# A change to a kernel

A Trainium2 kernel in raw Bass. Each change is traced through the code before it is run; then its result is given, and at the end why.

## The inputs

From the reference program:

~~~python
kernel_name = 'mk_gnn_preln_d4_gnn_r8_3c9b1d'
~~~

The reference program's inputs, by name, type and shape:

~~~text
x: float32 [6250, 128]
src: int32 [100000]
dst: int32 [100000]
edge_type_2: int32 [100000]
edge_weight1: float32 [100000, 1]
L0_gnn_Wn: float32 [128, 128]
L0_gnn_bn: float32 [128]
L0_gnn_WQ: float32 [4, 128, 128]
L0_gnn_bQ: float32 [4, 128]
L0_gnn_WK: float32 [4, 128, 128]
L0_gnn_bK: float32 [4, 128]
L0_gnn_WV: float32 [4, 128, 128]
L0_gnn_bV: float32 [4, 128]
L0_gnn_WO: float32 [4, 128, 128]
L0_gnn_bO: float32 [4, 128]
L0_gnn_ln_g: float32 [4, 128]
L0_gnn_ln_b: float32 [4, 128]
L0_gnn_Wout: float32 [128, 128]
L0_gnn_bout: float32 [128]
L1_gnn_Wk: float32 [128, 128]
L1_gnn_bk: float32 [128]
L1_gnn_Wq: float32 [128, 128]
L1_gnn_bq: float32 [128]
L1_gnn_Wv: float32 [128, 128]
L1_gnn_bv: float32 [128]
L1_gnn_a_rel: float32 [2, 8, 16, 16]
L1_gnn_m_rel: float32 [2, 8, 16, 16]
L1_gnn_p_rel: float32 [2, 8]
L1_gnn_Wa: float32 [128, 128]
L1_gnn_ba: float32 [128]
L1_gnn_skip: float32 []
L2_gnn_W: float32 [256, 128]
L2_gnn_b: float32 [128]
L3_gnn_W: float32 [128, 128]
L3_gnn_b: float32 [128]
~~~

## The kernel

This version passes the check below. Parts that the changes do not touch are left out, as marked.

~~~python
from contextlib import ExitStack
import numpy as np
import concourse.bass as bass
from concourse import mybir
F32 = mybir.dt.float32
BF16 = mybir.dt.bfloat16
I32 = mybir.dt.int32
F16 = mybir.dt.float16
ALU = mybir.AluOpType
ACT = mybir.ActivationFunctionType
AX = mybir.AxisListType
RMAX = bass.bass_isa.ReduceOp.max
P = 128
# ... lines 14 to 16 left out
NPAD = T * P
# ... lines 18 to 21 left out
ECOL = NCH + 4 * CH
# ... lines 23 to 56 left out
def ds(a, n):
    return bass.ds(a, n)
# ... lines 59 to 67 left out
    def wait(self, back=0):
        self.engine.wait_ge(self.sem, self.first + (self.n - back))
# ... lines 70 to 80 left out
def buf(nc, ctx, name, shape, dtype=F32):
    return ctx.enter_context(nc.sbuf_tensor(fresh(nc, name), shape, dtype))
# ... lines 83 to 87 left out
    k.ident = buf(nc, c, "ident", [P, P])
# ... lines 89 to 93 left out
    k.after = buf(nc, p, "after", [P, P])
# ... lines 95 to 117 left out
def edge_layout(nc, c, k, so, src, dst, kind, weight):
# ... lines 119 to 123 left out
    with ExitStack() as s:
        m = open_stage(nc, s, ["blank", "loaded", "converted"])
        raw = {n: buf(nc, s, f"{n}_raw", [P, ECOL], I32) for n in ("src", "dst", "kind")}
# ... lines 127 to 131 left out
        with nc.Block() as block:
            @block.gpsimd
            def _(pool):
                for n in ("src", "dst", "kind"):
                    pool.memset(raw[n][:], -1).then_inc(m["blank"], 1)
# ... lines 137 to 169 left out
                own = Steps(dve, m["own"])
# ... lines 171 to 184 left out
def histogram(nc, k, oh, deg, so, src, dst, weight):
    with ExitStack() as s:
# ... lines 187 to 189 left out
        with nc.Block() as block:
# ... lines 191 to 194 left out
            def _(act):
                act.wait_ge(m["background"], 1)
                for t in range(DENSE):
                    act.dma_start(k.masks_d[t * P * NPAD:(t + 1) * P * NPAD].rearrange("(p a c) r -> p a (c r)", p=P, c=NPAD // 4),
                                  k.unmasked[:].unsqueeze(1).to_broadcast([P, 4, NPAD // 4])).then_inc(k.cleared["masks"], 16)
# ... lines 200 to 219 left out
            def _(pe):
                pe.wait_ge(m["zeroed"], 1)
                pe.matmul(count[:, 0:T], zero[:], zero[:, 0:T], start=True, stop=True, skip_group_check=True)
                with pe.Fori(0, NCH // (2 * CH)) as i:
                    for q in range(2):
                        pe.wait_ge(m["hot"], i * 2 + (q + 1))
                        for c in range(CH):
                            mm = pe.matmul(count[:, 0:T], oh[q][:, 0:P, c], oh[q][:, P:P + T, c], start=False, stop=True,
                                           skip_group_check=True)
                        mm.then_inc(m["hot_used"], 1)
                pe.matmul(count[:, 0:T], zero[:], zero[:, 0:T], start=False, stop=True, skip_group_check=True).then_inc(m["summed"], 1)
# ... lines 231 to 235 left out
def order_nodes(nc, k, fill, empty, pieces_d, deg, place, words_d, resets_d, sched, perm, deg_p, runs, dn):
    with ExitStack() as s:
# ... lines 238 to 264 left out
        base = buf(nc, s, "base", [P, T])
# ... lines 266 to 271 left out
        before = buf(nc, s, "map_before", [T, WORDS], BF16)
# ... lines 273 to 297 left out
        with nc.Block() as block:
# ... lines 299 to 310 left out
            def _(dve):
                own = Steps(dve, m["own"])
# ... lines 313 to 404 left out
                dve.sem_inc(m["marked"], 1)
# ... lines 406 to 489 left out
            def _(pe):
# ... lines 491 to 504 left out
                pe.transpose(turned_ps[0:T, 0:P], deg_p[:], k.ident[:]).then_inc(m["turned"], 1)
# ... lines 506 to 508 left out
                pe.matmul(cum_ps[0:1, 2, 0:T], most[:], k.ident[0:T, 0:T], start=True, stop=True).then_inc(m["blocks_summed"], 1)
                pe.wait_ge(m["marked"], 1)
# ... lines 511 to 541 left out
def lay_runs(nc, k, runs, list_d, x_d, w_d, b_d, table_d):
    with ExitStack() as s:
# ... lines 544 to 560 left out
        at = [buf(nc, s, f"em_at{g}", [P, GT, P]) for g in range(2)]
# ... lines 562 to 570 left out
        with nc.Block() as block:
# ... lines 572 to 581 left out
                own = Steps(dve, m["own"])
# ... lines 583 to 625 left out
            def _(sp):
                sp.dma_start(w[:], w_d).then_inc(m["given"], 16)
                sp.dma_start(b[:], b_d).then_inc(m["given"], 16)
                for g in range(NGT):
# ... lines 630 to 632 left out
                    if g == NGT - 1:
                        sp.wait_ge(m["padded"], 2)
                        sp.dma_start(x[g % 3][0:LAST, GT - 1, :], x_d[(T - 1) * P:N]).then_inc(loaded[g], 16)
                    sp.dma_start(x[g % 3][:, 0:t1 - g * GT, :], x_d[g * GT * P:t1 * P].rearrange("(t p) c -> p t c", p=P)).then_inc(loaded[g], 16)
# ... lines 637 to 641 left out
            def _(act):
                act.wait_ge(m["padded"], 1)
                for i in range(NGT + 3):
# ... lines 645 to 657 left out
                    if 2 <= i <= NGT + 1:
# ... lines 659 to 662 left out
                        act.copy(at[g % 2][:], turned_ps[g % 2][:, 0:GT, :]).then_inc(m["turned"], 1)
# ... lines 664 to 701 left out
def place_edges(nc, k, key_f, oh, place, records, ell_d, plan):
    G2 = 2 * CH
    HC = CH // 2
    with ExitStack() as s:
# ... lines 706 to 733 left out
        def at(column):
            return nc.s_assert_within(first + column, 0, ECOL - CH, skip_runtime_bounds_check_because=
                                      "the first column is over zero only where a single step is run")
        with nc.Block() as block:
            @block.vector
            def _(dve):
# ... lines 740 to 756 left out
                ranks(Steps(dve, m["own"]), 0)
                with dve.Fori(0, steps) as i:
                    for q in range(2):
                        own = Steps(dve, m["own"], i * (2 * PER) + (q * PER + CH))
# ... lines 761 to 768 left out
                        one_hots(dve, k, oh[q], at(i * G2 + (q + 2) * CH)).then_inc(m["hot"], 1)
# ... lines 770 to 786 left out
                        dve.tensor_copy(rec[q][:], records[:, ds(at((i * 2 + q) * CH), CH), :]).then_inc(m["addressed"], 1)
            @block.tensor
            def _(pe):
# ... lines 790 to 809 left out
                with pe.Fori(0, steps) as i:
                    for q in range(2):
                        g = i * 2 + (q + 1)
                        for c in range(CH):
# ... lines 814 to 816 left out
                            pe.matmul(ps_cnt[:, 0:T], oh[q][:, 0:P, c], oh[q][:, P:P + T, c], start=False, stop=True,
                                      skip_group_check=True).then_inc(m["added"], 1)
# ... lines 819 to 885 left out
NEAR = 12
# ... lines 887 to 892 left out
THIRDS = 3
# ... lines 894 to 898 left out
SC = 16
# ... lines 900 to 929 left out
    so.base = buf(nc, c, "sort_base", [ROWS2, 1])
# ... lines 931 to 971 left out
                own = Steps(dve, m["own"])
# ... lines 973 to 997 left out
def place_rest(nc, k, so, sched, chunks):
    with ExitStack() as s:
# ... lines 1000 to 1004 left out
        with nc.Block() as block:
            @block.tensor
            def _(pe):
                pe.matmul(turned[0:1, 0, 0:ROWS2], so.base[:], k.ident[0:ROWS2, 0:ROWS2], start=True, stop=True)
                pe.matmul(turned[0:1, 1, 0:ROWS2], so.most[:], k.ident[0:ROWS2, 0:ROWS2], start=True, stop=True).then_inc(m["turned"], 1)
            @block.vector
            def _(dve):
                own = Steps(dve, m["own"])
# ... lines 1013 to 1045 left out
        at = buf(nc, s, "rest_at", [P, T])
# ... lines 1047 to 1052 left out
        with nc.Block() as block:
            @block.vector
            def _(dve):
                dve.memset(blank[:], 0.0).then_inc(m["set"], 1)
                dve.memset(seen[:], 0.0)
                dve.sem_inc(m["own"], 1)
                PER = 7
                with dve.Fori(0, steps) as i:
                    own = Steps(dve, m["own"], i * PER + 1)
# ... lines 1062 to 1079 left out
                    dve.wait_ge(m["scattered"], i * 32 + 32)
# ... lines 1081 to 1099 left out
            def _(pool):
                pool.dma_start(so.list_d[0:P], so.lane[:]).then_inc(m["scattered"], 32)
                pool.wait_ge(m["scattered"], 32)
                pool.wait_ge(m["set"], 2)
                with pool.Fori(0, steps) as i:
                    pool.wait_ge(m["addressed"], i * 3 + 3)
                    pool.sem_inc(m["passed"], 1)
                    for r in range(2):
                        pool.indirect_dma_start(so.list_d, bass.IndirectOffsetOnAxis(idx[:, r:r + 1], 0), rec[:, r:r + 1], None
                                                ).then_inc(m["scattered"], 16)
                ended = pool.value_load(plan[0:1, 1:2], min_val=1, max_val=SORTED)
                pool.wait_ge(m["scattered"], ended * 32 + 32)
        close_stage(nc, m)
def near_edges(nc, k, so, chunks, sweeps):
    with ExitStack() as s:
# ... lines 1115 to 1166 left out
                    own = Steps(dve, m["own"])
# ... lines 1168 to 1205 left out
        with nc.Block() as block:
            @block.tensor
            def _(pe):
                pe.matmul(left_ps[0:1, 0:T], left[:, 0:1], k.ident[0:T, 0:T], start=True, stop=True).then_inc(m["turned"], 1)
            @block.vector
            def _(dve):
                own = Steps(dve, m["own"])
# ... lines 1213 to 1223 left out
def tile_pass(nc, k, mode, table_d, so, chunks, sweeps, rows_d, residual_d=None):
    weigh = mode == "weigh"
    with ExitStack() as s:
# ... lines 1227 to 1297 left out
        with nc.Fori(0, turns) as e, nc.Fori(0, again) as again_i:
            with nc.Block() as block:
# ... lines 1300 to 1354 left out
                    own = Steps(dve, m["own"])
# ... lines 1356 to 1521 left out
                def _(pe):
# ... lines 1523 to 1544 left out
                    def second(g):
                        pe.wait_ge(m["turned"], turn_no[g, 1])
                        for j in range(late_tiles(g).stop - late_tiles(g).start):
                            mm = pe.matmul(new[:, j, :], turned[1][:, j, :], (k.w22 if weigh else k.w3)[:], start=False, stop=True,
                                           skip_group_check=True)
                        mm.then_inc(m["multiplied"], 1)
                    def gather(t):
                        for i in range(HOTS):
# ... lines 1553 to 1555 left out
                            for c in (2 * i, 2 * i + 1):
                                h, at = c // (NEAR // THIRDS), c % (NEAR // THIRDS) * P
# ... lines 1558 to 1594 left out
def edge_pass(nc, k, mode, table_d, table_rows, width, list_d, words_d, resets_d, sched, fetch=None, sort=None, room=None, dn=None):
    B = PAIRS
    R = 1 if mode == "attend" else 16
    HW = 8 * (D_HEAD + 1)
    W = {"attend": P + 1, "heads": R * (D_HEAD + 1)}[mode]
    gw = {"attend": P + 1, "heads": 2 * P}[mode]
    ends = "summed" if mode == "attend" else "block_summed"
    with ExitStack() as s:
# ... lines 1603 to 1618 left out
        if mode == "heads":
# ... lines 1620 to 1623 left out
            kept = buf(nc, s, "kept", [P, W])
# ... lines 1625 to 1629 left out
        RS = R * (S + 2)
# ... lines 1631 to 1640 left out
        if mode == "attend":
# ... lines 1642 to 1653 left out
            sum_ps = psum(nc, s, "dense_sums", [P, 512], F32)
# ... lines 1655 to 1658 left out
        if sort is not None:
# ... lines 1660 to 1667 left out
            at = to_tile[:].rearrange("p c r t -> p (c r t)")[:, 0:T * SC].rearrange("p (t c) -> p t c", c=SC)
# ... lines 1669 to 1702 left out
        with nc.Fori(0, epochs) as e:
# ... lines 1704 to 1715 left out
            with nc.Block() as block:
# ... lines 1717 to 1740 left out
                def _(pool):
                    def body(i, sorting, d, part):
                        for q in range(2):
# ... lines 1744 to 1747 left out
                            for j in range(S):
# ... lines 1749 to 1754 left out
                                if sorting and (q, j) == (1, 3):
                                    pool.wait_ge(m["evicted"], i + 1)
                                    pool.sem_inc(m["passed"], 1)
                                    pool.indirect_dma_start(so.list_d, bass.IndirectOffsetOnAxis(so.idx[:], 0), so.stretch[:], None
                                                            ).then_inc(m["scattered"], 16)
                    if sort is not None:
                        pool.dma_start(so.list_d[0:P], so.lane[:]).then_inc(m["scattered"], 16)
                    turns(pool, body)
                    if sort is not None:
                        pool.wait_ge(m["scattered"], 16 * TURNS + 16)
                @block.tensor
                def _(pe):
                    def clear(q):
                        if mode == "attend":
                            return pe.matmul(total[:, q], k.ident_bf[:], nothing[:].unsqueeze(1).to_broadcast([P, 3, W]), start=True, stop=True,
                                             skip_group_check=True)
# ... lines 1771 to 1785 left out
                    def place(i):
# ... lines 1787 to 1790 left out
                        pe.matmul(count_ps, totals[:].rearrange("p r t -> p (r t)"), so.one_bf[:], start=True, stop=True,
                                  skip_group_check=True).then_inc(m["placed"], 1)
# ... lines 1793 to 1814 left out
                    def turn_queries(i):
                        pe.wait_ge(m["asked"], i + 1)
                        pe.wait_ge(m["power_t"], i * (2 * UNITS) + 1)
                        pe.transpose(power_ps[:, 0:P], asked[:], k.ident[:]).then_inc(m["asked_ps"], 1)
# ... lines 1819 to 1964 left out
                def _(dve):
# ... lines 1966 to 2003 left out
                    def add_dense(i, u):
# ... lines 2005 to 2007 left out
                        if u == 0:
                            dve.tensor_copy(dense[:], sum_ps[:, 0:P + 1]).then_inc(m["dense_taken"], 1)
# ... lines 2010 to 2033 left out
                    def sort_step(own, i, turn, column, step):
# ... lines 2035 to 2056 left out
                        if step == 5:
                            dve.wait_ge(m["before"], i + 1)
                            own(dve.tensor_tensor(at[:], before_ps.unsqueeze(2).to_broadcast([P, T, SC]), seen[:], ALU.add))
                            dve.wait_ge(m["scattered"], i * 16 + 16)
# ... lines 2061 to 2066 left out
                        if step == 6:
                            own.wait()
                            for ts in (slice(0, T // 2), slice(T // 2, T)):
                                own(dve.tensor_tensor(at[:, ts], at[:, ts], hot[:, ts], ALU.mult))
                        if step == 8:
                            own.wait()
                            own(dve.tensor_reduce(rank[:], at[:].rearrange("p t c -> p c t"), AX.X, ALU.add))
# ... lines 2074 to 2084 left out
                    def body(i, sorting, d, part):
                        for q in range(2):
                            own = Steps(dve, m["own"], i * (2 * PER + 1) + q * PER)
# ... lines 2088 to 2134 left out
                            marks = resets[q][:] if mode == "attend" else aside[:, 0:RS]
                            own(dve.tensor_tensor_scan(flat[1], marks, flat[0], 0.0, ALU.max, ALU.min))
                            own.wait()
                            own(dve.tensor_tensor_scan(flat[1][:, RS - 2::-1], marks[:, RS - 1:0:-1], flat[1][:, RS - 2::-1], 0.0, ALU.max, ALU.min))
# ... lines 2139 to 2176 left out
                    own = Steps(dve, m["own"], ended * (2 * PER + 1))
# ... lines 2178 to 2184 left out
            if fetch is not None:
                nc.sync.wait_ge(m["fetched"], 16 * FETCHED[fetch[2]])
# ... lines 2187 to 2196 left out
def scatter_rows(pool, k, m, done, rows, table_d):
    for t in range(T):
        if t % GT == 0:
            pool.wait_ge(done, t // GT + 1)
        pool.indirect_dma_start(table_d, bass.IndirectOffsetOnAxis(k.perm[:, t:t + 1], 0), rows[:, t, :], None).then_inc(m["scattered"], 16)
    pool.wait_ge(m["scattered"], 16 * T)
# ... lines 2203 to 2211 left out
    own = Steps(dve, m["split"], first)
# ... lines 2213 to 2222 left out
def linear(nc, k, prepare, weights, finish, bias, width=P, names=(), per_prepare=0, per_finish=0, extra=None,
# ... lines 2224 to 2227 left out
    with ExitStack() as s:
        m = open_stage(nc, s, ["own", "split", "prepared", "turned_ps", "turned", "multiplied", "taken", "to_act", "from_act",
                               "scattered", "laid_out", *names])
        b = Bag()
        b.a = [buf(nc, s, f"lin_a{r}", [P, GT, P]) for r in range(n)]
        b.at = [buf(nc, s, f"lin_at{r}", [P, GT, P]) for r in range(n)]
# ... lines 2234 to 2244 left out
        with nc.Block() as block:
            @block.vector
            def _(dve):
                own = Steps(dve, m["own"])
# ... lines 2249 to 2280 left out
            def _(pe):
                def turn(g, r):
                    for j in range(GT):
                        mm = pe.transpose(turned_ps[:, j, :], b.a[r][:, j, :], k.ident[:])
                    mm.then_inc(m["turned_ps"], 1)
                def multiply(g):
                    for j0 in range(0, GT, per_bank):
                        j1 = min(j0 + per_bank, GT)
                        for r in range(3):
                            pe.matmul(b.out[:, j0:j1, 0:width], k.ones_bf[:],
                                      parts[:, r, :].unsqueeze(1).to_broadcast([1, j1 - j0, width]), start=(r == 0), stop=False,
                                      skip_group_check=True)
                        for j in range(j0, j1):
                            for r in range(n):
                                mm = pe.matmul(b.out[:, j, 0:width], b.at[r][:, j, :], weights[r], start=False,
                                               stop=(r == n - 1), skip_group_check=True)
# ... lines 2297 to 2308 left out
            def _(act):
                act.sem_inc(m["taken"], 1)
                def turned(g):
                    for r in range(n):
                        act.wait_ge(m["turned_ps"], g * n + (r + 1))
                        act.copy(b.at[r][:], turned_ps[:, 0:GT, :]).then_inc(m["turned"], 1)
# ... lines 2315 to 2362 left out
            @block.sync
            def _(sp):
                for out, src in pairs:
                    sp.dma_start(out, src).then_inc(m["loaded"], 16)
                sp.wait_ge(m["loaded"], 16 * len(pairs))
        close_stage(nc, m)
# ... lines 2369 to 2376 stand in the diff
    def matrix(n, j):
        return I[f"L0_gnn_{n}"][ds(j, 1)].rearrange("a i j -> (a i) j")
    def column(n, j):
        return I[f"L0_gnn_{n}"][ds(j, 1)].rearrange("a (p n) -> (a p) n", n=1)
# ... lines 2381 to 2387 stand in the diff
        act.dma_start(k.w1[:], I["L0_gnn_Wout"]).then_inc(m["fetched"], 16)
        act.dma_start(k.b1[:], row(I["L0_gnn_bout"])).then_inc(m["fetched"], 16)
        return
    act.dma_start(k.raw["WQ"][:], matrix("WQ", l + 1)).then_inc(m["fetched"], 16)
# ... lines 2392 to 2406 stand in the diff
        den = buf(nc, s, "lt_den", [P, T])
        share = buf(nc, s, "lt_share", [P, T])
        early = buf(nc, s, "lt_early", [P, 1])
        a = [buf(nc, s, f"lt_a{r}", [P, GB, P]) for r in range(2)]
        at = [buf(nc, s, f"lt_at{r}", [P, GB, P]) for r in range(2)]
        z = [buf(nc, s, f"lt_z{r}", [P, GB, P]) for r in range(2)]
        ht = [buf(nc, s, f"lt_ht{r}", [P, GB, P]) for r in range(2)]
        stats = buf(nc, s, "lt_stats", [P, GB, 6])
        mv = [buf(nc, s, f"lt_mv{r}", [P, GB, 2]) for r in range(2)]
        root = [buf(nc, s, f"lt_root{r}", [P, GB]) for r in range(2)]
        rstd = [buf(nc, s, f"lt_rstd{r}", [P, GB]) for r in range(2)]
        nb = [buf(nc, s, f"lt_nb{r}", [P, GB]) for r in range(2)]
        w_ps = psum(nc, s, "lt_w", [P, 4, P], F32)
        made_ps = psum(nc, s, "lt_made", [P, 4, P], F32)
        turned_ps = psum(nc, s, "lt_turned", [P, GB, P], F32)
        sum_ps = [psum(nc, s, f"lt_sum{r}", [P, GB, P], F32) for r in range(2)]
        rows_ps = psum(nc, s, "lt_rows", [P, GB, P], F32)
        next_ps = rows_ps
        out_ps = psum(nc, s, "lt_out", [P, GB, P if last else 256], F32)
        w2 = k.w1 if last else wz
# ... lines 2427 to 2439 stand in the diff
                        pe.wait_ge(m["raw"], 4)
                        both = next_ps[:].rearrange("p a b -> p (a b)")
                        pe.matmul(both[:, 0:P + 1], wt["WQ"][:, 0:P], wt["WK"][:], start=True, stop=True)
                        pe.matmul(both[0:1, 2 * P:3 * P + 1], k.bq[:], wt["WK"][:], start=True, stop=True).then_inc(m["made_ps"], 1)
                def spread_bias():
                    if not last:
                        pe.wait_ge(m["made"], 3)
                    b_row = k.b1[:] if last else bz[:]
                    pe.matmul(made_ps[:].rearrange("p a b -> p (a b)")[:, P:P + W2], k.ones[0:1, :], b_row, start=True, stop=True
                              ).then_inc(m["spread_ps"], 1)
                for i in range(NGB + 4):
                    if i < NGB:
# ... lines 2452 to 2454 left out
                            pe.wait_ge(m["turned"], g)
                        for j, t in enumerate(group_tiles(g)):
                            mm = pe.transpose(turned_ps[:, j, :], a[g % 2][:, j, :], k.ident[:])
                        mm.then_inc(m["turned_ps"], 1)
                    if 0 <= i - 1 < NGB:
                        g = i - 1
# ... lines 2461 to 2474 stand in the diff
                        if g == 1:
                            spread_bias()
                    if 0 <= i - 3 < NGB:
                        g = i - 3
                        pe.wait_ge(m["stored"], g + 1)
                        if g:
                            pe.wait_ge(m["rows"], g)
                        elif not last:
                            pe.wait_ge(m["made"], 3)
                        for j, t in enumerate(group_tiles(g)):
                            mm = pe.transpose(rows_ps[:, j, :], k.h[:, t, :], k.ident[:])
                        mm.then_inc(m["rows_ps"], 1)
                    if 0 <= i - 4 < NGB:
# ... lines 2488 to 2491 left out
                        for j, t in enumerate(group_tiles(g)):
# ... lines 2493 to 2495 left out
            def _(act):
                def weigh(g):
                    if g >= 2:
                        act.wait_ge(m["turned_ps"], g - 1)
                    for j, t in enumerate(group_tiles(g)):
# ... lines 2501 to 2505 left out
                for i in range(NGB + 4):
                    if 0 <= i - 2 < NGB:
# ... lines 2508 to 2510 left out
                    if i < NGB:
                        g = i
                        n = len(group_tiles(g))
# ... lines 2514 to 2516 left out
                        act.copy(at[g % 2][:, 0:n], turned_ps[:, 0:n]).then_inc(m["turned"], 1)
                    if i + 1 < NGB:
                        weigh(i + 1)
                    if 0 <= i - 2 < NGB:
# ... lines 2521 to 2524 left out
                        for j, t in enumerate(group_tiles(g)):
                            ins = act.activation(z[g % 2][:, j, :], sum_ps[g % 2][:, j, :], ACT.Identity, bias=nb[g % 2][:, j:j + 1],
                                                 scale=rstd[g % 2][:, j:j + 1])
                        ins.then_inc(m["normed"], 1)
                    if 0 <= i - 3 < NGB:
                        g = i - 3
                        n = len(group_tiles(g))
# ... lines 2532 to 2536 left out
            def _(dve):
                own = Steps(dve, m["own"])
                own(dve.tensor_scalar(den[:], k.acc[:, 0:T, P:P + 1].rearrange("p t a -> p (t a)"), 0.5, None, ALU.max))
                for r in range(2):
                    own(dve.memset(mv[r][:], 1.0))
                if not last:
                    own(dve.tensor_copy(wt["WK"][:, P:P + 1], k.bk[:]))
                own.wait()
# ... lines 2545 to 2551 stand in the diff
                    dve.tensor_copy(wt[n][:, 0:P], w_ps[:, r + 1, :]).then_inc(m["raw"], 1)
                def next_weights():
                    if not last:
                        scale = 1.0 / float(np.sqrt(P))
                        both = next_ps[:].rearrange("p a b -> p (a b)")
# ... lines 2557 to 2562 left out
                for i in range(NGB + 4):
                    if 0 <= i - 2 < NGB:
# ... lines 2565 to 2572 left out
                    if 0 <= i - 1 < NGB:
                        g = i - 1
                        n = len(group_tiles(g))
                        dve.wait_ge(m["summed_ps"], g + 1)
                        for j in range(n):
                            own(dve.bn_stats(stats[:, j, :], sum_ps[g % 2][:, j, :]))
# ... lines 2579 to 2588 left out
                    if 0 <= i - 2 < NGB:
                        g = i - 2
                        n = len(group_tiles(g))
                        mine = k.h[:, g * GB:g * GB + n, :]
# ... lines 2593 to 2597 left out
                    if 0 <= i - 4 < NGB:
                        g = i - 4
                        n = len(group_tiles(g))
# ... lines 2601 to 2603 left out
                        if last:
                            dve.wait_ge(m[f"kept{g}"], 16 * n)
                            mine = k.x[:, g * GB:g * GB + n, :]
                            own(dve.tensor_tensor(mine, mine, bias[:].unsqueeze(1).to_broadcast([P, n, P]), ALU.add))
                            own.wait()
                            dve.tensor_tensor(mine, mine, out_ps[:, 0:n, :], ALU.add).then_inc(m["out_taken"], 1)
                        else:
                            dve.tensor_tensor(k.q[:, g * GB:g * GB + n, :], out_ps[:, 0:n, 0:W2],
                                              bias[:].unsqueeze(1).to_broadcast([P, n, W2]), ALU.add).then_inc(m["out_taken"], 1)
# ... lines 2613 to 2624 stand in the diff
                        pool.indirect_dma_start(k.table_d, bass.IndirectOffsetOnAxis(k.perm[:, t:t + 1], 0), k.h[:, t, :], None
                                                ).then_inc(m["scattered"], 16)
                    pool.wait_ge(m["scattered"], 16 * T)
        close_stage(nc, m)
def norm_rows(nc, k, rows_d, table_d):
    with ExitStack() as s:
# ... lines 2631 to 2651 left out
                own = Steps(dve, m["own"])
# ... lines 2653 to 2686 left out
def heads_weights(nc, k, I):
    with ExitStack() as s:
# ... lines 2689 to 2694 left out
        bv = buf(nc, s, "hw_bv", [P, 1])
# ... lines 2696 to 2701 left out
        with nc.Block() as block:
# ... lines 2703 to 2706 left out
            def _(sp):
                sp.wait_ge(m["blank"], 1)
                for r in range(2):
                    for h in range(8):
                        d = slice(h * D_HEAD, (h + 1) * D_HEAD)
                        sp.dma_start(mix[d, 2 * r, d], I["L1_gnn_a_rel"][r, h]).then_inc(m["loaded"], 16)
                sp.dma_start(pr[:].rearrange("p r h -> p (r h)"),
                             I["L1_gnn_p_rel"].rearrange("r h -> (r h)").partition_broadcast(P)).then_inc(m["loaded"], 16)
                for o, n in ((wk[:], "Wk"), (wv[:], "Wv"), (k.w1[:], "Wq")):
                    sp.dma_start(o, I[f"L1_gnn_{n}"]).then_inc(m["loaded"], 16)
                for o, n in ((bk[:], "bk"), (bv[:], "bv")):
                    sp.dma_start(o, I[f"L1_gnn_{n}"].rearrange("(p n) -> p n", n=1), allow_slow_non_contiguous=True
                                 ).then_inc(m["loaded"], 16)
                sp.dma_start(k.b1[:], row(I["L1_gnn_bq"])).then_inc(m["loaded"], 16)
                sp.wait_ge(m["loaded"], 16 * 39)
            @block.scalar
            def _(act):
                act.wait_ge(m["blank"], 1)
                for r in range(2):
                    for h in range(8):
                        d = slice(h * D_HEAD, (h + 1) * D_HEAD)
                        act.dma_start(mix[d, 2 * r + 1, d], I["L1_gnn_m_rel"][r, h]).then_inc(m["loaded"], 16)
# ... lines 2729 to 2744 left out
            def _(pe):
                pe.wait_ge(m["loaded"], 16 * 39)
                pe.transpose(ps[:, 0, :], wk[:], k.ident[:])
                pe.transpose(ps[:, 1, :], wv[:], k.ident[:]).then_inc(m["turned_ps"], 1)
                pe.wait_ge(m["turned"], 2)
                pe.wait_ge(m["scaled"], 3)
                for c in range(4):
                    wt, bc = ((wkt, bk), (wvt, bv))[c % 2]
# ... lines 2753 to 2757 left out
def heads_project(nc, k):
    with ExitStack() as s:
        m = open_stage(nc, s, ["own", "to_act", "from_act", "prepared", "turned_ps", "turned", "multiplied", "taken", "kv_ps",
                               "kv_taken", "biased_ps", "biased"]
                       + [f"scattered{j}" for j in range(GT)])
        scattered = [m[f"scattered{j}"] for j in range(GT)]
        b = Bag()
        b.a = [buf(nc, s, "hp_a", [P, GT, P])]
        at = buf(nc, s, "hp_at", [P, GT, P])
# ... lines 2767 to 2777 left out
        with nc.Block() as block:
            @block.vector
            def _(dve):
                own = Steps(dve, m["own"])
# ... lines 2782 to 2794 left out
                def pairs(g, first=False):
                    for j in range(GT):
                        dve.wait_ge(m["kv_ps"], g * GT + (j + 1))
                        if not first:
                            dve.wait_ge(scattered[j], g * 16)
# ... lines 2800 to 2812 left out
            def _(pe):
# ... lines 2814 to 2818 left out
                with pe.Fori(0, NGT) as g:
                    pe.wait_ge(m["prepared"], g + 1)
                    for j in range(GT):
                        mm = pe.transpose(turned_ps[:, j, :], b.a[0][:, j, :], k.ident[:])
# ... lines 2823 to 2825 left out
                    for j in range(GT):
                        mm = pe.matmul(q_ps[:, j, :], at[:, j, :], k.w1[:], start=True, stop=True)
                    mm.then_inc(m["multiplied"], 1)
                    for j in range(GT):
                        pe.wait_ge(m["kv_taken"], g * GT + (j + 5 if j < GT - KVB else j + KVB))
                        pe.matmul(kv_ps[:, j % KVB, :], at[:, j, :], k.wkv[:], start=True, stop=True).then_inc(m["kv_ps"], 1)
            @block.scalar
            def _(act):
                part = norm_act(k, lambda b: b.a[0])
                def turned(g):
                    act.wait_ge(m["turned_ps"], g + 1)
                    act.copy(at[:], turned_ps[:, 0:GT, :]).then_inc(m["turned"], 1)
# ... lines 2838 to 2843 left out
            def _(pool):
                for t in range(T):
                    pool.wait_ge(m["kv_taken"], GT + t + 1)
                    pool.indirect_dma_start(k.pairs_d.rearrange("(n r) c -> n (r c)", r=2), bass.IndirectOffsetOnAxis(k.perm[:, t:t + 1], 0),
                                            kv[:, t % GT, :], None).then_inc(scattered[t % GT], 16)
                for j in range(GT):
                    pool.wait_ge(scattered[j], 16 * NGT)
# ... lines 2851 to 2878 left out
def take_nodes(nc, k, I, deg, dn, list_d):
    with ExitStack() as s:
        m = open_stage(nc, s, ["loaded", "turned", "split0", "split1", "gated", "powered", "own", "given", "weights_ps", "weights",
                               "made_ps", "made", "biased_ps", "biased", "turned_ps", "rows_turned", "multiplied", "taken",
                               "marked", "marks_ps", "marks", "laid", "cleared", "listed", "counted", "logs", "numbered", "addressed",
                               "scat0", "scat1"] + [f"got{g}" for g in range(NGT)])
        got = [m[f"got{g}"] for g in range(NGT)]
        raw = buf(nc, s, "late_raw", [P, P])
# ... lines 2887 to 2895 left out
        at = [buf(nc, s, f"pr_at{r}", [P, GT, P]) for r in range(2)]
# ... lines 2897 to 2919 left out
        with nc.Block() as block:
            @block.gpsimd
            def _(pool):
# ... lines 2923 to 2927 left out
                pool.iota(lane_at[:], [[0, 1]], base=0, channel_multiplier=NPAD, allow_small_or_imprecise_dtypes=True).then_inc(m["numbered"], 1)
# ... lines 2929 to 2947 left out
            def _(sp):
                sp.dma_start(dmeta[:].rearrange("p (g s) r -> p g (s r)", s=S), list_d[0:DCOLS // S].rearrange("g p r -> p g r")
                             ).then_inc(m["listed"], 16)
                for out_, src in ((w["WQ"][:], I["L0_gnn_WQ"][0]), (w["WK"][:], I["L0_gnn_WK"][0])):
                    sp.dma_start(out_, src).then_inc(m["given"], 16)
                for n, o in (("bQ", bq[:]), ("bK", wt["WK"][:, P:P + 1])):
                    sp.dma_start(o, I[f"L0_gnn_{n}"][0:1].rearrange("a (p n) -> (a p) n", n=1), allow_slow_non_contiguous=True
                                 ).then_inc(m["given"], 16)
                for o, src in ((k.wa[:], I["L1_gnn_Wa"]), (k.ba[:], row(I["L1_gnn_ba"])), (k.w21[:], I["L2_gnn_W"][0:P]),
                               (k.w22[:], I["L2_gnn_W"][P:2 * P]), (raw[:], I["L3_gnn_W"]), (line[0][:], row(I["L2_gnn_b"])),
                               (line[1][:], row(I["L3_gnn_b"]))):
                    sp.dma_start(o, src).then_inc(m["loaded"], 16)
                sp.dma_start(gate[:, 0:1], I["L1_gnn_skip"].partition_broadcast(P)).then_inc(m["gated"], 16)
                sp.dma_start(k.marks_d[1].rearrange("(t p) -> t p", p=P), k.ones[0:T, :]).then_inc(m["laid"], 16)
                sp.wait_ge(m["marks"], 1)
                sp.dma_start(k.marks_d[0].rearrange("(t p) -> t p", p=P), rows[:]).then_inc(m["laid"], 16)
                sp.wait_ge(m["laid"], 32)
            @block.scalar
            def _(act):
                act.wait_ge(m["gated"], 16)
                act.activation(gate[:, 1:2], gate[:, 0:1], ACT.Exp, scale=-1.0).then_inc(m["powered"], 1)
                for g in range(NGT):
# ... lines 2970 to 2972 left out
                    act.copy(at[g % 2][:], turned_ps[g % 2][:, 0:GT, :]).then_inc(m["rows_turned"], 1)
# ... lines 2974 to 2977 left out
            def _(dve):
                dve.tensor_scalar(mark[:], deg[:], 0.0, None, ALU.is_gt).then_inc(m["marked"], 1)
# ... lines 2980 to 2983 left out
                for r, n in enumerate(w):
                    dve.tensor_copy(wt[n][:, 0:P], small[:, r, :]).then_inc(m["weights"], 1)
                dve.wait_ge(m["made_ps"], 1)
                scale = 1.0 / float(np.sqrt(P))
                dve.tensor_scalar(wz[:], made[:, 0:P + 1], scale, None, ALU.mult).then_inc(m["made"], 1)
                dve.tensor_scalar(bz[:], made[0:1, 256:256 + P + 1], scale, None, ALU.mult).then_inc(m["made"], 1)
                dve.wait_ge(m["biased_ps"], 1)
                dve.tensor_copy(bias[:], made[:, 0:P + 1]).then_inc(m["biased"], 1)
# ... lines 2992 to 2998 stand in the diff
                    split_bias(dve, {"split": m[f"split{i}"]}, line[i][:], parts, rest[i])
                dve.wait_ge(m["turned"], 1)
                dve.tensor_copy(k.w3[:], small[:, 3, :])
                own = Steps(dve, m["own"])
                dve.wait_ge(m["powered"], 1)
# ... lines 3004 to 3016 left out
                for t in range(DENSE):
# ... lines 3018 to 3025 left out
                    own(dve.tensor_scalar(to[:, 0:n], mine[:, 0:n], lane_at[:], float(t * P * NPAD - 1), ALU.add, ALU.add))
# ... lines 3027 to 3061 left out
            def _(pe):
                def turn(g):
# ... lines 3064 to 3066 left out
                    for j in range(GT):
                        mm = pe.transpose(turned_ps[g % 2][:, j, :], k.h[:, g * GT + j, :], k.ident[:])
                    mm.then_inc(m["turned_ps"], 1)
                def multiply(g):
                    pe.wait_ge(m["rows_turned"], g + 1)
                    for j in range(GT):
# ... lines 3073 to 3075 left out
                        pe.matmul(out[t % 2][:, 0:P + 1], at[g % 2][:, j, :], wz[:], start=True, stop=True).then_inc(m["multiplied"], 1)
                pe.wait_ge(m["given"], 64)
                for r, n in enumerate(w):
                    mm = pe.transpose(small[:, r, :], w[n][:], k.ident[:])
# ... lines 3080 to 3085 left out
                pe.wait_ge(m["marked"], 1)
                pe.transpose(small[0:T, 2, :], mark[:], k.ident[:]).then_inc(m["marks_ps"], 1)
                pe.wait_ge(m["loaded"], 16 * 7)
                pe.wait_ge(m["marks"], 1)
                pe.transpose(small[:, 3, :], raw[:], k.ident[:]).then_inc(m["turned"], 1)
# ... lines 3091 to 3096 left out
def gnn_kernel(nc, I, out_d):
    with ExitStack() as c:
        k = Bag()
        dram = lambda n, shape, dt=F32: nc.dram_tensor(n, shape, dt, kind="Internal").ap()
        k.layers = I["L0_gnn_WQ"].shape[0]
        k.scrap_d = dram("scrap_d", [2, P, REC], I32)
        k.table_d = dram("table_d", [NPAD, P])
        k.pairs_d = dram("pairs_d", [2 * NPAD, 2 * P])
        k.rows_d = dram("rows_d", [NPAD, P])
        k.made_d = dram("made_d", [NPAD, P])
# ... lines 3107 to 3116 left out
        k.marks_d = dram("marks_d", [2, NPAD])
# ... lines 3118 to 3123 left out
        with ExitStack() as p:
            constants(nc, c, p, k)
            edge_layout(nc, p, k, so, I["src"], I["dst"], I["edge_type_2"], I["edge_weight1"].rearrange("e a -> (e a)"))
# ... lines 3127 to 3131 left out
            k.unmasked = buf(nc, p, "unmasked", [P, NPAD // 4])
            k.cleared = open_stage(nc, p, ["masks"])
            split_keys(nc, k, k.dst_f)
            histogram(nc, k, oh, deg, so, I["src"], I["dst"], I["edge_weight1"].rearrange("e a -> (e a)"))
            with ExitStack() as q:
# ... lines 3137 to 3150 left out
                lay_runs(nc, k, runs, L.list_d[0:SPARE].rearrange("(g p s) r -> g p (s r)", p=P, s=S), I["x"], I["L0_gnn_Wn"],
                         row(I["L0_gnn_bn"]), k.table_d)
# ... lines 3153 to 3178 left out
        k.perm = L.perm
        listed = (L.list_d[0:NG * P * S].rearrange("(g p s) r -> g p (s r)", p=P, s=S),
                  L.words_d, L.resets_d, L.sched)
        k.marks = k.acc[:, 0:T, P + 1:2 * P + 1]
        with ExitStack() as s:
            k.raw = {n: buf(nc, s, f"raw_{n}", [P, P]) for n in ("WQ", "WK", "WV", "WO")}
# ... lines 3185 to 3199 stand in the diff
            k.wkv = buf(nc, s, "wkv", [P, 4 * P])
            k.bkv = buf(nc, s, "bkv", [1, 4 * P])
            heads_weights(nc, k, I)
            heads_project(nc, k)
        edge_pass(nc, k, "heads", k.pairs_d, 2 * NPAD, 2 * P, *listed, room=so.store)
        with ExitStack() as s:
# ... lines 3206 to 3229 left out
INPUTS = ["x", "src", "dst", "edge_type_2", "edge_weight1"] + [f"L0_gnn_{n}" for n in (
    "Wn", "bn", "WQ", "bQ", "WK", "bK", "WV", "bV", "WO", "bO", "ln_g", "ln_b", "Wout", "bout")] + [
    f"L1_gnn_{n}" for n in ("Wk", "bk", "Wq", "bq", "Wv", "bv", "a_rel", "m_rel", "p_rel", "Wa", "ba", "skip")] + [
# ... lines 3233 to 3246 left out
~~~

## The check

Each version is built for the chip and then run in the instruction-level simulator with its race detector on. The run must end, and the outputs must be finite and agree with the reference within bounds. A version can fail by a data race, a semaphore race, a deadlock, NaN or inf, wrong values, a read of memory that it has not written, or a refusal by the build. The simulator fills memory that was never written with NaN and refuses most reads of bytes that still belong to an earlier tile.

## Change 1, to the kernel above

~~~diff
--- before.py
+++ after.py
@@ -2369,8 +2369,9 @@
 def row(v, l=None):
     return v.rearrange("(a n) -> a n", a=1)
 GB = 4
-FETCHED = {False: 10, True: 8}
+FETCHED = {False: 9, True: 7}
 NGB = -(-T // GB)
+BROWS = 32 * (GB - 1) + 2
 def group_tiles(g):
     return range(g * GB, min(g * GB + GB, T))
 def fetch_layer(act, m, k, I, l, last):
@@ -2381,7 +2382,6 @@
     act.dma_start(k.raw["WV"][:], matrix("WV", l)).then_inc(m["fetched"], 16)
     act.dma_start(k.raw["WO"][:], matrix("WO", l)).then_inc(m["fetched"], 16)
     act.dma_start(k.bv[:], column("bV", l), allow_slow_non_contiguous=True).then_inc(m["fetched"], 16)
-    act.dma_start(k.add2[1:2], I["L0_gnn_bO"][ds(l, 1)]).then_inc(m["fetched"], 16)
     for n, o in (("ln_g", k.gb), ("ln_b", k.bb)):
         act.dma_start(o[:], I[f"L0_gnn_{n}"][ds(l, 1)].rearrange("a n -> (a n)").partition_broadcast(P)).then_inc(m["fetched"], 16)
     if last:
@@ -2392,15 +2392,17 @@
     act.dma_start(k.raw["WK"][:], matrix("WK", l + 1)).then_inc(m["fetched"], 16)
     act.dma_start(k.bq[:], column("bQ", l + 1), allow_slow_non_contiguous=True).then_inc(m["fetched"], 16)
     act.dma_start(k.bk[:], column("bK", l + 1), allow_slow_non_contiguous=True).then_inc(m["fetched"], 16)
-def layer_turn(nc, k, last, x_d):
+def layer_turn(nc, k, I, l, last):
+    x_d = I["x"]
     made = ["WV"] if last else ["WV", "WQ", "WK"]
     W2 = P if last else P + 1
     with ExitStack() as s:
         m = open_stage(nc, s, ["own", "shares", "raw_ps", "raw", "made_ps", "made", "spread_ps", "weighed", "turned_ps", "turned",
                                "summed_ps", "stat", "rooted", "scale", "normed", "stored", "rows_ps", "rows", "out_ps", "out_taken",
-                               "scattered", "marked"] + [f"kept{g}" for g in range(NGB if last else 0)])
+                               "scattered", "marked", "unmarked"] + [f"kept{g}" for g in range(NGB if last else 0)])
         wt = {n: buf(nc, s, f"wt_{n}", [P, P + 1]) for n in made}
         wvo = buf(nc, s, "wvo", [P, P])
+        add4 = buf(nc, s, "lt_add", [P, GB, P])
         wz = buf(nc, s, "wz", [P, P + 1])
         bz = buf(nc, s, "bz", [1, P + 1])
         bias = buf(nc, s, "lt_bias", [P, W2])
@@ -2427,13 +2429,18 @@
         with nc.Block() as block:
             @block.sync
             def _(sp):
-                sp.dma_start(k.marks[0:2], k.marks_d.rearrange("r (t p) -> r t p", p=P)).then_inc(m["marked"], 16)
+                sp.wait_ge(m["unmarked"], 2)
+                of_group = k.marks_d[:, 0:(NGB - 1) * GB * P].rearrange("r (g j p) -> r j g p", j=GB, p=P)
+                for j in range(GB):
+                    sp.dma_start(k.marks[32 * j:32 * j + 2, 0:NGB - 1, :], of_group[:, j]).then_inc(m["marked"], 16)
+                    sp.dma_start(add4[32 * j + 1:32 * j + 2, j, :], I["L0_gnn_bO"][ds(l, 1)]).then_inc(m["marked"], 16)
+                sp.dma_start(k.marks[0:2, NGB - 1, :], k.marks_d[:, (NGB - 1) * GB * P:NPAD]).then_inc(m["marked"], 16)
             @block.tensor
             def _(pe):
                 for r, n in enumerate(made):
                     pe.transpose(w_ps[:, r, :], k.raw[n][:], k.ident[:])
-                pe.matmul(w_ps[0:1, 3, :], k.bv[:], k.raw["WO"][:], start=True, stop=True).then_inc(m["raw_ps"], 1)
-                pe.wait_ge(m["raw"], 2)
+                pe.matmul(w_ps[0:BROWS, 3, :], k.bv[:].to_broadcast([P, BROWS]), k.raw["WO"][:], start=True, stop=True).then_inc(m["raw_ps"], 1)
+                pe.wait_ge(m["raw"], 1)
                 pe.matmul(made_ps[:, 0, :], wt["WV"][:, 0:P], k.raw["WO"][:], start=True, stop=True).then_inc(m["made_ps"], 1)
                 def next_weights():
                     if not last:
@@ -2461,14 +2468,17 @@
                         pe.wait_ge(m["turned"], g + 1)
                         if g == 0:
                             pe.wait_ge(m["made"], 1)
-                            pe.wait_ge(m["marked"], 16)
+                            pe.wait_ge(m["marked"], 16 * (2 * GB + 1))
+                            pe.wait_ge(m["raw"], 2)
                         if g >= 2:
                             pe.wait_ge(m["normed"], g - 1)
-                        for j, t in enumerate(group_tiles(g)):
-                            o = sum_ps[g % 2][:, j, :]
-                            pe.matmul(o, k.ident[:], k.h[:, t, :], start=True, stop=False)
-                            pe.matmul(o, k.marks[0:2, t, :], k.add2[0:2], start=False, stop=False)
-                            mm = pe.matmul(o, at[g % 2][:, j, :], wvo[:], start=False, stop=True)
+                        n = len(group_tiles(g))
+                        pe.matmul(sum_ps[g % 2][:, 0:n, :], k.ident[:], k.h[:, g * GB:g * GB + n, :], start=True, stop=False,
+                                  skip_group_check=True)
+                        pe.matmul(sum_ps[g % 2][:, 0:n, :], k.marks[0:BROWS, g, :], add4[0:BROWS, 0:n, :], start=False, stop=False,
+                                  skip_group_check=True)
+                        for j in range(n):
+                            mm = pe.matmul(sum_ps[g % 2][:, j, :], at[g % 2][:, j, :], wvo[:], start=False, stop=True, skip_group_check=True)
                         mm.then_inc(m["summed_ps"], 1)
                         if g == 0:
                             next_weights()
@@ -2545,7 +2555,12 @@
                 dve.reciprocal(share[:], den[:]).then_inc(m["shares"], 1)
                 dve.wait_ge(m["raw_ps"], 1)
                 dve.tensor_copy(wt["WV"][:, 0:P], w_ps[:, 0, :]).then_inc(m["raw"], 1)
-                dve.tensor_copy(k.add2[0:1], w_ps[0:1, 3, :]).then_inc(m["raw"], 1)
+                for j in range(GB - 1):
+                    if j == 0:
+                        dve.wait_ge(m["unmarked"], 2)
+                    own(dve.tensor_copy(add4[32 * j:32 * j + 1, j, :], w_ps[32 * j:32 * j + 1, 3, :]))
+                own.wait()
+                dve.tensor_copy(add4[BROWS - 2:BROWS - 1, GB - 1, :], w_ps[BROWS - 2:BROWS - 1, 3, :]).then_inc(m["raw"], 1)
                 dve.wait_ge(m["made_ps"], 1)
                 dve.tensor_copy(wvo[:], made_ps[:, 0, :]).then_inc(m["made"], 1)
                 for r, n in enumerate(made[1:]):
@@ -2613,12 +2628,16 @@
             if last:
                 @block.gpsimd
                 def _(pool):
+                    pool.memset(add4[:], 0.0).then_inc(m["unmarked"], 1)
+                    pool.memset(k.marks[:, 0:NGB, :], 0.0).then_inc(m["unmarked"], 1)
                     for t in range(T):
                         pool.indirect_dma_start(k.x[:, t, :], None, x_d, bass.IndirectOffsetOnAxis(k.perm[:, t:t + 1], 0),
                                                 bounds_check=N - 1, oob_is_err=False).then_inc(m[f"kept{t // GB}"], 16)
             if not last:
                 @block.gpsimd
                 def _(pool):
+                    pool.memset(add4[:], 0.0).then_inc(m["unmarked"], 1)
+                    pool.memset(k.marks[:, 0:NGB, :], 0.0).then_inc(m["unmarked"], 1)
                     for t in range(T):
                         if t % GB == 0:
                             pool.wait_ge(m["stored"], t // GB + 1)
@@ -2992,7 +3011,6 @@
                 dve.wait_ge(m["marks_ps"], 1)
                 dve.tensor_copy(rows[:], small[0:T, 2, :]).then_inc(m["marks"], 1)
                 dve.memset(k.acc[:, :, 0:P + 1], 0.0)
-                dve.memset(k.add2[:], 0.0)
                 dve.memset(k.x[:], 0.0)
                 dve.wait_ge(m["loaded"], 16 * 7)
                 for i, parts in enumerate((k.parts2, k.parts3)):
@@ -3185,15 +3203,14 @@
             k.bq = buf(nc, s, "bq", [P, 1])
             k.bk = buf(nc, s, "bk", [P, 1])
             k.bv = buf(nc, s, "bv", [P, 1])
-            k.add2 = buf(nc, s, "add2", [P, P])
             k.gb = buf(nc, s, "ln_g", [P, P])
             k.bb = buf(nc, s, "ln_b", [P, P])
             take_nodes(nc, k, I, L.deg, dn, listed[0])
             with nc.Fori(0, k.layers - 1) as l:
                 edge_pass(nc, k, "attend", k.table_d, NPAD, P, *listed[0:3], dn.sched, fetch=(I, l, False), sort=(so, l), dn=dn)
-                layer_turn(nc, k, False, I["x"])
+                layer_turn(nc, k, I, l, False)
             edge_pass(nc, k, "attend", k.table_d, NPAD, P, *listed[0:3], dn.sched, fetch=(I, k.layers - 1, True), sort=(so, k.layers - 1), dn=dn)
-            layer_turn(nc, k, True, I["x"])
+            layer_turn(nc, k, I, k.layers - 1, True)
         place_rest(nc, k, so, L.sched, chunks)
         near_edges(nc, k, so, chunks, sweeps)
         with ExitStack() as s:
~~~

### Trace

1. Hunks in order.
 - `FETCHED` drops 10/8 to 9/7; `BROWS = 32 * 3 + 2 = 98`.
 - `fetch_layer` loses the bO load into `k.add2`.
 - `layer_turn` takes `I, l, last`; new semaphore `unmarked`; new buffer `add4` [P, 4, P], 2 KiB per partition.
 - SP: one marks DMA becomes nine DMAs on `marked`.
 - PE: the bv·WO product is made on 98 rows of `w_ps`; the `raw` wait falls from 2 to 1.
 - PE main loop: h and marks matmuls become one per group, N = n·128; waits `marked` 144 and `raw` 2.
 - DVE: one copy to `add2` becomes four copies to `add4`.
 - Pool: two memsets before its loops, in both variants.
 - `take_nodes` loses the `add2` memset; `add2` is deallocated; the two calls change.

2. `FETCHED`. Non-last: WV, WO, bv, ln_g, ln_b, WQ, WK, bq, bk = 9. Last: WV, WO, bv, ln_g, ln_b, Wout, bout = 7. Both agree with the new table, so `nc.sync.wait_ge(m["fetched"], 16 * FETCHED[...])` neither hangs nor passes early.

3. Shape of the tail DMA: `k.marks[0:2, NGB - 1, :]` takes 128 columns, the source `(NGB - 1) * GB * P:NPAD` has (T − 4(NGB−1))·128. They agree only if T mod 4 is 1. T's definition is left out. The heads code gives help: pool waits `16 * NGT` on each of GT semaphores over `range(T)`, so T = GT·NGT. The `j + 5 if j < GT - KVB else j + KVB` wait fits slot reuse for KVB = 4, GT = 7. T is then a multiple of 7, and 21 or 49 satisfies the slice. With T = 21, NGB = 6 and the last group holds tile 20 alone. The printed lines permit the shape but do not fix T.

4. Marks layout, T = 21 as example. `of_group` is r j g p over 20 tiles; `of_group[:, j]` is [2, 5, 128], to `marks[32j:32j+2, 0:5, :]`. Tile t = 4g + j sits on rows 32j and 32j+1 of group g. Group 0, j = 3: rows 96, 97, inside BROWS. Group 5: rows 0, 1 only. Row 0 of `marks_d` is the degree mark, row 1 ones; `add4[32j, j]` gets bv·WO and `add4[32j+1, j]` gets bO. Pairing matches the former `add2[0:1]` and `add2[1:2]`.

5. The wide product: out[p, j, c] = Σ over 98 rows of marks[r, g, p]·add4[r, j, c]. For j = 2 only rows 64, 65 of `add4` are non-zero, so tile j receives its own two terms. Can an unwritten row give 0·NaN? `pool.memset(add4[:], 0.0)` covers all rows, and `memset(k.marks[:, 0:NGB, :], 0.0)` covers every group, including rows 2 to 97 of the last. Not reachable, given the ordering checked next.

6. Order of zeroing and filling. SP runs `wait_ge(m["unmarked"], 2)` before any DMA; only two increments exist, one per memset, so 2 means both completed on all Pool cores. DVE waits the same value at j = 0, before its first `add4` write. DVE rows 0, 32, 64, 96 and DMA rows 1, 33, 65, 97 are disjoint. No unordered overlap is found here.

7. `marked`: 4 marks + 4 bO + 1 tail = 9 increments of 16 = 144 = `16 * (2 * GB + 1)`. Sharing a semaphore among DMAs in flight is dangerous only for an intermediate threshold, by the DMA page of the Trainium skill; here the full total is awaited, so all nine have landed.

8. `raw`: 1 from `wt["WV"]`, 2 from the row-96 copy, then WQ, WK give 3 and 4 for the existing wait of 4. Does 2 imply rows 0, 32, 64 landed? They go through `own(...)`, and `own.wait()` stands before the row-96 copy, so yes. PE's early `raw` 1 wait protects only `wt["WV"]` used by the `made_ps` matmul; `add4` is guarded by `raw` 2 at g == 0, ahead of the first sum. Later groups follow on the same queue.

9. Cycle? DVE's new wait depends on Pool memsets, which wait on nothing in the block. PE's `raw` 2 depends on DVE reaching past `raw_ps` 1 and Pool. The shares needed for weighing come from the earlier reciprocal. No loop closes back.

10. PSUM. `w_ps[0:98, 3, :]` uses 98 stationary columns from `k.bv[:].to_broadcast([P, BROWS])`, a zero element step along the free dimension, with dim 0 still one row. Every copied row holds the same bv·WO. DVE reads after `raw_ps`; PE then writes `made_ps`, a separate tensor, and the shape [P, 4, P] fp32 of `w_ps` fills a 2 KiB bank. The copies start at 0, 32, 64, 96 with source and target on the same partition. Whether the builder objects to a zero-step stationary operand, the Trainium skill does not say; a stepped one, `oh[q][:, 0:P, c]`, is in the kernel.

11. Accumulation in `sum_ps`: the h matmul with `start=True` writes n·128 columns, at most 512 fp32, one bank. It sets bits on all of them; marks and per-tile `wvo` matmuls add with `start=False`. PSUM's rule is that a start clears the whole bank's bits on the quadrants the matmul writes, here all four; formerly each tile's start came after the previous tile's complete sum, now there is a single start before all sums. No partial sum is lost. The reuse wait `normed` g − 1 is kept, so group 2 rewrites bank 0 after group 0 was normed. Tail n = 1: `add4[0:98, 0:1]`.

12. `bO` by `I["L0_gnn_bO"][ds(l, 1)]` on SP: [1, 128] into `add4[32j+1:32j+2, j, :]`. `l` is the loop value in the Fori and `k.layers - 1` after it, the same layer as the previous fetch gave. Correct bias per layer.

13. Does zeroing all partitions of `k.marks` damage something? It lies in `acc[:, 0:T, P+1:2P+1]`; DVE reads `acc[..., P:P+1]` for `den`, a different column, and the memset of accumulators covers 0:P+1. Other users of those columns on rows 2 to 127 are not printed. Inside the stage, no printed line touches them.

14. Space: +2048 B in the stage, −512 B outside; the total cannot be formed. Remaining `add2` uses: none printed.

15. Weighing: the riskiest new access is PE's 98-row read of `marks` and `add4`, closed by `unmarked` 2, `marked` 144 and `raw` 2 with `own.wait()`. Residual doubts are T mod 4, the broadcast stationary operand and hidden uses of `acc`. No fault follows from the printed lines; the run is expected to pass.

Verdict before the run: it passes the check (chance of passing: 83 in 100).

### Result

The version passed the check. It also gave the right result on a Trainium2 chip.

## Why change 1 passed

A near version was refused by the build:

~~~text
AssertionError: ran out of SBUF while allocating tensor sort_to_tile_4806 (dt.float32[128, 16, 2, 49]); need 6272B, have 4800B (base=224544, top=229344)
  line 3259, in kernel: gnn_kernel(nc, handles, out)
  line 3207, in gnn_kernel: edge_pass(nc, k, "attend", k.table_d, NPAD, P, *listed[0:3], dn.sched, fetch=(I, l, False), sort=(so, l), dn=dn)
  line 1667, in edge_pass: to_tile = buf(nc, s, "sort_to_tile", [P, SC, 2, T])
  line 82, in buf: return ctx.enter_context(nc.sbuf_tensor(fresh(nc, name), shape, dtype))
~~~

From that version to this one (the hunks that bear on the fault; 5 others are left out):

~~~diff
--- before.py
+++ after.py
@@ -2404,4 +2403,5 @@
         wt = {n: buf(nc, s, f"wt_{n}", [P, P + 1]) for n in made}
         wvo = buf(nc, s, "wvo", [P, P])
+        add4 = buf(nc, s, "lt_add", [P, GB, P])
         wz = buf(nc, s, "wz", [P, P + 1])
         bz = buf(nc, s, "bz", [1, P + 1])
@@ -2430,8 +2430,9 @@
             @block.sync
             def _(sp):
-                sp.wait_ge(m["unmarked"], 1)
+                sp.wait_ge(m["unmarked"], 2)
                 of_group = k.marks_d[:, 0:(NGB - 1) * GB * P].rearrange("r (g j p) -> r j g p", j=GB, p=P)
                 for j in range(GB):
                     sp.dma_start(k.marks[32 * j:32 * j + 2, 0:NGB - 1, :], of_group[:, j]).then_inc(m["marked"], 16)
+                    sp.dma_start(add4[32 * j + 1:32 * j + 2, j, :], I["L0_gnn_bO"][ds(l, 1)]).then_inc(m["marked"], 16)
                 sp.dma_start(k.marks[0:2, NGB - 1, :], k.marks_d[:, (NGB - 1) * GB * P:NPAD]).then_inc(m["marked"], 16)
             @block.tensor
@@ -2468,5 +2469,5 @@
                         if g == 0:
                             pe.wait_ge(m["made"], 1)
-                            pe.wait_ge(m["marked"], 16 * (GB + 1))
+                            pe.wait_ge(m["marked"], 16 * (2 * GB + 1))
                             pe.wait_ge(m["raw"], 2)
                         if g >= 2:
@@ -2556,7 +2557,9 @@
                 dve.tensor_copy(wt["WV"][:, 0:P], w_ps[:, 0, :]).then_inc(m["raw"], 1)
                 for j in range(GB - 1):
-                    own(dve.tensor_copy(k.add4[32 * j:32 * j + 1, j, :], w_ps[32 * j:32 * j + 1, 3, :]))
-                own.wait()
-                dve.tensor_copy(k.add4[BROWS - 2:BROWS - 1, GB - 1, :], w_ps[BROWS - 2:BROWS - 1, 3, :]).then_inc(m["raw"], 1)
+                    if j == 0:
+                        dve.wait_ge(m["unmarked"], 2)
+                    own(dve.tensor_copy(add4[32 * j:32 * j + 1, j, :], w_ps[32 * j:32 * j + 1, 3, :]))
+                own.wait()
+                dve.tensor_copy(add4[BROWS - 2:BROWS - 1, GB - 1, :], w_ps[BROWS - 2:BROWS - 1, 3, :]).then_inc(m["raw"], 1)
                 dve.wait_ge(m["made_ps"], 1)
                 dve.tensor_copy(wvo[:], made_ps[:, 0, :]).then_inc(m["made"], 1)
@@ -2626,4 +2629,5 @@
                 @block.gpsimd
                 def _(pool):
+                    pool.memset(add4[:], 0.0).then_inc(m["unmarked"], 1)
                     pool.memset(k.marks[:, 0:NGB, :], 0.0).then_inc(m["unmarked"], 1)
                     for t in range(T):
@@ -2633,4 +2637,5 @@
                 @block.gpsimd
                 def _(pool):
+                    pool.memset(add4[:], 0.0).then_inc(m["unmarked"], 1)
                     pool.memset(k.marks[:, 0:NGB, :], 0.0).then_inc(m["unmarked"], 1)
                     for t in range(T):
@@ -3007,5 +3012,4 @@
                 dve.tensor_copy(rows[:], small[0:T, 2, :]).then_inc(m["marks"], 1)
                 dve.memset(k.acc[:, :, 0:P + 1], 0.0)
-                dve.memset(k.add4[:], 0.0)
                 dve.memset(k.x[:], 0.0)
                 dve.wait_ge(m["loaded"], 16 * 7)
@@ -3200,5 +3204,4 @@
             k.bk = buf(nc, s, "bk", [P, 1])
             k.bv = buf(nc, s, "bv", [P, 1])
-            k.add4 = buf(nc, s, "add4", [P, GB, P])
             k.gb = buf(nc, s, "ln_g", [P, P])
             k.bb = buf(nc, s, "ln_b", [P, P])
~~~

The easiest place to break is where the wider bias tile lives. `add4 = buf(nc, s, "lt_add", [P, GB, P])` holds 4·128·4 = 2048 B per partition and is taken from `layer_turn`'s own `ExitStack`, so it is not held while `edge_pass` allocates.

The near version held `k.add4` beside `k.raw` across both functions. Its message, from the `edge_pass` call, asks 6272 B (16·2·49·4) for `sort_to_tile` and finds 4800 B, so it is 1472 B short. Dropping the 2048 B line leaves about 6848 B, 576 B spare. With the old 512 B `k.add2` the same sum gives about 6336 B, 64 B spare. The message and the changed allocation line together show the rule: buffers still held by an outer stack count against the inner stage.

The move makes the tile fresh in every layer, so it must be zeroed and loaded there. `pool.memset(add4[:], 0.0)` writes all rows. `sp.wait_ge(m["unmarked"], 2)` and DVE's wait for the same 2 hold back the bO DMAs and the row copies. PE then waits `16 * (2 * GB + 1)` = 144 and `raw` 2, with `own.wait()` before the last row copy. Removing any of these waits is not run.

The trace in hindsight. The forecast was right. Steps 5 to 8 decided the ordering: full zeroing, `unmarked` 2, all nine DMAs at 144, and `raw` 2 behind `own.wait()`. Step 14 records the sizes, +2048 B in the stage and −512 B outside, but does not draw the point that mattered: `edge_pass` gains 512 B over the passing kernel, because `add4` is not live there. Step 3 rested on the left-out T; the message's 49 gives NGB = 13 and a last group of one tile, so the tail slice fits. Step 10's broadcast stationary operand was left open; the build took it, and the chip gave the right result. Step 13's unseen users of `k.acc` did no harm in these runs.

To carry over. When a buffer grows, check which stages run while its owning stack is open, and compare the freed and added bytes at each. If it moves into an inner stage, check that every byte read there is zeroed or loaded again on each entry, behind waits for the full counts.
